# A change to a kernel

A Trainium2 kernel in raw Bass. Each change is traced through the code before it is run; then its result is given, and at the end why.

## The inputs

From the reference program:

~~~python
kernel_name = 'mk_seq_postln_d1_jaxref_r4_5e6651'
_drawn_inputs = setup_inputs
def setup_inputs(seed: int=0):
    np.random.seed(seed)
    _w = jnp.asarray
    def _L0_attn_setup():
        import math
        import jax, jax.numpy as jnp
        import numpy as np
        B, S, DIM, HEADS = (1, 512, 256, 16)
        HEAD_DIM = DIM // HEADS
        key = jax.random.key(seed)
        ks = jax.random.split(key, 6)
        scale = DIM ** (-0.5)
        x = jax.random.normal(ks[0], (B, S, DIM), jnp.float32)
        wq = jax.random.normal(ks[1], (DIM, DIM), jnp.float32) * scale
        wk = jax.random.normal(ks[2], (DIM, DIM), jnp.float32) * scale
        wv = jax.random.normal(ks[3], (DIM, DIM), jnp.float32) * scale
        wo = jax.random.normal(ks[4], (DIM, DIM), jnp.float32) * scale
        pope_bias = -jax.random.uniform(ks[5], (HEADS, HEAD_DIM), jnp.float32) * 3.0
        return {'x': x, 'wq': wq, 'wk': wk, 'wv': wv, 'wo': wo, 'pope_bias': pope_bias}
    _L0_attn_in = _L0_attn_setup()
    def _L0_ffn_setup():
        import math
        import jax, jax.numpy as jnp
        import numpy as np
        D_MODEL = 256
        D_HIDDEN = 1024
        N_EXPERTS = 8
        TOP_K = 2
        CAPACITY_FACTOR = 1.25
        key = jax.random.key(seed)
        ks = jax.random.split(key, 8)
        s = 0.02
        x = jax.random.normal(ks[0], (4, 512, D_MODEL), dtype=jnp.float32)
        router_w = jax.random.normal(ks[1], (D_MODEL, N_EXPERTS), dtype=jnp.float32) * s
        router_b = jnp.zeros((N_EXPERTS,), dtype=jnp.float32)
        w1 = jax.random.normal(ks[2], (N_EXPERTS, D_MODEL, D_HIDDEN), dtype=jnp.float32) * s
        b1 = jnp.zeros((N_EXPERTS, D_HIDDEN), dtype=jnp.float32)
        w2 = jax.random.normal(ks[3], (N_EXPERTS, D_HIDDEN, D_MODEL), dtype=jnp.float32) * s
        b2 = jnp.zeros((N_EXPERTS, D_MODEL), dtype=jnp.float32)
        return {'x': x, 'router_w': router_w, 'router_b': router_b, 'w1': w1, 'b1': b1, 'w2': w2, 'b2': b2}
    _L0_ffn_in = _L0_ffn_setup()
    _d = {'L0_attn_x': _L0_attn_in['x'], 'L0_attn_wq': _L0_attn_in['wq'], 'L0_attn_wk': _L0_attn_in['wk'], 'L0_attn_wv': _L0_attn_in['wv'], 'L0_attn_wo': _L0_attn_in['wo'], 'L0_attn_pope_bias': _L0_attn_in['pope_bias'], 'L0_ffn_router_w': _L0_ffn_in['router_w'], 'L0_ffn_router_b': _L0_ffn_in['router_b'], 'L0_ffn_w1': _L0_ffn_in['w1'], 'L0_ffn_b1': _L0_ffn_in['b1'], 'L0_ffn_w2': _L0_ffn_in['w2'], 'L0_ffn_b2': _L0_ffn_in['b2']}
    _x0 = _d['L0_attn_x']
    _d['L0_attn_x'] = jax.random.normal(jax.random.fold_in(jax.random.key(seed), 1), (4, 1024, 256), dtype=_x0.dtype)
    del _x0
    return _d
def setup_inputs(seed=0):
    import zlib
    import numpy as np
    out = dict(_drawn_inputs(seed))
    spreads = {'L0_ffn_router_b': (0.0, 0.473), 'L0_ffn_b1': (0.0, 0.8), 'L0_ffn_b2': (0.0, 0.4)}
    factors = {}
    for name, (base, spread) in spreads.items():
        noise = np.random.default_rng([zlib.crc32(name.encode()), seed]).standard_normal(out[name].shape)
        drawn = base * np.exp(spread * noise) if base else spread * noise
        out[name] = jnp.asarray(drawn.astype(out[name].dtype))
    for name, factor in factors.items():
        out[name] = (out[name] * factor).astype(out[name].dtype)
    return out
~~~

## The kernel

This version passes the check below. Parts that the changes do not touch are left out, as marked.

~~~python
from contextlib import ExitStack
import concourse.bass as bass
from concourse import mybir
F32 = mybir.dt.float32
F32R = mybir.dt.float32r
BF16 = mybir.dt.bfloat16
I32 = mybir.dt.int32
ALU = mybir.AluOpType
ACT = mybir.ActivationFunctionType
AX = mybir.AxisListType
P = 128
BATCH, SEQ, DIM, HEADS = 4, 1024, 256, 16
HD = DIM // HEADS
EXPERTS, HIDDEN = 8, 1024
TOKENS = BATCH * SEQ
CAP = -(-TOKENS * 5 // (EXPERTS * 4))
SLOTS = EXPERTS * CAP
EPS = 1e-5
PI = 3.1415927410125732
KC = DIM // P
TB = SEQ // P
GH = 4
GROUPS = HEADS // GH
HALF = SEQ // 2
STEPS = 2 * TB
NG = BATCH * GROUPS
NSTEP = NG * STEPS
ROWS = 3 * 2 * HD
BOUND = 60.0
ST = CAP // P
HK = HIDDEN // P
CH = CAP // 2
OOB = 2 * SLOTS
def misc_schedule():
    at = {}
# ... lines 36 to 55 stand in the diff
            put(s0 + t["project"][i], ("project", b, i))
            put(s0 + t["turn"][i], ("turn", b, i))
            put(s0 + t["router"][i], ("router", b, i))
# ... lines 59 to 68 stand in the diff
    jobs = misc_schedule()
    first, last = min(jobs), NSTEP + TAIL[True]["place"] + 1
    number, n = {}, 0
    for s in range(first, last + 1):
        for job in jobs.get(s, ()):
            number[job] = n
            n += 1
    split_d = nc.dram_tensor("split_scratch", (2, BATCH, 2, HEADS, 2 * HD, SEQ), F32).ap()
    disp_d = nc.dram_tensor("dispatched", (SLOTS, DIM), F32).ap()
    x1_d = nc.dram_tensor("x1_scratch", (TOKENS, DIM), F32).ap()
    eo_d = nc.dram_tensor("expert_out", (SLOTS, DIM), F32).ap()
    with ExitStack() as both:
        sb2 = lambda name, shape, dt=F32: both.enter_context(nc.sbuf_tensor(name, shape, dt))
        ident = sb2("ident", [P, P])
        gather_idx = sb2("gather_idx", [P, BATCH * TB, 2], I32)
        gate_w = sb2("gate_w", [P, BATCH * TB, 2])
        attention(nc, jobs, number, first, last, x_d, xT_d, wq_d, wk_d, wv_d, wo_d, bias_d, wr_d,
                  br_d, trig_d, ident_d, tri_d, blocks_d, rev_d, base_d, split_d, disp_d,
                  x1_d, ident, gather_idx, gate_w)
        experts(nc, w1_d, b1_d, w2_d, b2_d, disp_d, x1_d, eo_d, ident, gather_idx, gate_w, out)
def attention(nc, jobs, number, first, last, x_d, xT_d, wq_d, wk_d, wv_d, wo_d, bias_d, wr_d, br_d,
              trig_d, ident_d, tri_d, blocks_d, rev_d, base_d, split_d, disp_d, x1_d,
              ident, gather_idx, gate_w):
    with ExitStack() as ctx:
        sb = lambda name, shape, dt=F32: ctx.enter_context(nc.sbuf_tensor(name, shape, dt))
        sem = lambda name: ctx.enter_context(nc.semaphore(name))
        qtrig = sb("qtrig", [P, 2, SEQ])
        ktrig = sb("ktrig", [P, KC, 2, SEQ])
        wqkv = sb("wqkv", [P, 3, KC, DIM])
        woT = sb("woT", [P, KC, DIM])
        wr = sb("wr", [P, KC, EXPERTS])
        br = sb("br", [P, EXPERTS])
        tri_f = sb("tri_f", [P, P])
        tri = sb("tri", [P, P], BF16)
        ones = sb("ones", [P, P], BF16)
        blocks_f = sb("blocks_f", [P, P])
        blocks = sb("blocks", [P, P], BF16)
        square = sb("square", [P, HALF], BF16)
        ones_col = sb("ones_col", [P, 1])
        rev = sb("rev", [P, TB, EXPERTS])
        slot_base = sb("slot_base", [P, TB, EXPERTS])
        zeros = sb("zeros", [P, DIM])
        ang = sb("ang", [P, 6, KC])
        xT = sb("xT", [P, KC, SEQ])
        raw = sb("raw", [P, HALF])
        soft = sb("soft", [P, HALF])
        emb = sb("emb", [P, 2, HALF])
        split = [sb(f"split{i}", [P, 2, 2, HALF], F32R) for i in range(2)]
# ... lines 117 to 120 left out
        qst = [sb(f"qst{i}", [ROWS + 1, GH, SEQ], F32R) for i in range(2)]
        kst = [sb(f"kst{i}", [ROWS + 1, GH, SEQ], F32R) for i in range(2)]
        val = [sb(f"val{i}", [P, TB, HEADS, HD + 1]) for i in range(2)]
        NPB, NSB = 4, 3
        prob = [sb(f"prob{i}", [P, 2 * HALF]) for i in range(NPB)]
        oraw = sb("oraw", [P, HALF])
        oden = sb("oden", [P, HALF])
        onorm = sb("onorm", [P, HALF])
        aT = sb("aT", [P, KC, SEQ])
        res = sb("res", [P, TB, DIM])
        stats = sb("stats", [P, TB, 6])
        mv = sb("mv", [P, TB, 2])
        lnt = sb("lnt", [P, 5, TB])
        x1T = sb("x1T", [P, 2, KC, P])
        rt = sb("rt", [P, 12, TB, EXPERTS])
        rs = sb("rs", [P, 16, TB])
        mask = sb("mask", [P, TB, EXPERTS], BF16)
        before = sb("before", [P, EXPERTS], BF16)
        scatter_idx = sb("scatter_idx", [P, 2, TB], I32)
        gmax = sb("gmax", [P, 2 * GH * TB])
        gneg = sb("gneg", [P, GH * TB])
        grow = sb("grow", [GH * TB, P], F32R)
# ... lines 143 to 148 stand in the diff
        s_actchain = sem("s_actchain")
        s_angle, s_sin = sem("s_angle"), sem("s_sin")
        s_full, s_free = sem("s_misc_full"), sem("s_misc_free")
        s_abs, s_soft = sem("s_abs"), sem("s_soft")
        s_split = sem("s_split")
        s_store = [sem(f"s_store{i}") for i in range(4)]
        s_square, s_over, s_flag = sem("s_square"), sem("s_over"), sem("s_flag")
        s_fill = [sem(f"s_fill{i}") for i in range(2)]
        s_score, s_exp, s_pv = sem("s_score"), sem("s_exp"), sem("s_pv")
        s_ofree, s_norm, s_aT = sem("s_ofree"), sem("s_onorm"), sem("s_aT")
        s_var, s_rstd, s_x1 = sem("s_var"), sem("s_rstd"), sem("s_x1")
        s_logit, s_gexp, s_mask, s_idx = sem("s_logit"), sem("s_gexp"), sem("s_mask"), sem("s_idx")
# ... lines 161 to 167 stand in the diff
        def tail_at(s, what):
            for b in range(BATCH):
                if s == STEPS * GROUPS * (b + 1) + TAIL[b == BATCH - 1][what]:
                    return b
# ... lines 172 to 183 stand in the diff
            sp.dma_start(ident[:], ident_d).then_inc(s_const, 16)
            sp.dma_start(tri_f[:], tri_d).then_inc(s_const, 16)
            sp.dma_start(blocks_f[:], blocks_d).then_inc(s_const, 16)
            sp.dma_start(rev[:].rearrange("p t e -> p (t e)"), rev_d).then_inc(s_const, 16)
            sp.dma_start(slot_base[:].rearrange("p t e -> p (t e)"), base_d).then_inc(s_const, 16)
            sp.dma_start(res[:], x_d[0]).then_inc(s_res, 16)
            def fill(grp):
                b, h0, par = grp // GROUPS, GH * (grp % GROUPS), grp % 2
                for i in range(4):
                    sp.wait_ge(s_store[i], 32 * (grp // 2 + 1))
                if grp >= 2:
                    sp.wait_ge(s_score, 2 * STEPS * (grp - 1))
                for qk, stack, terms in ((0, qst, (0, 0, 1)), (1, kst, (0, 1, 0))):
                    for r, part in enumerate(terms):
                        sp.dma_start(stack[par][2 * HD * r:2 * HD * (r + 1)].bitcast(F32),
                                     split_d[qk, b, part, h0:h0 + GH].rearrange("h r n -> r h n")
                                     ).then_inc(s_fill[par], 16)
                sp.dma_start(qst[par][ROWS:ROWS + 1].bitcast(F32),
                             zeros[0:GH * SEQ // DIM, :]).then_inc(s_fill[par], 16)
                sp.wait_ge(s_flag, grp // 2 + 1)
                flag = sp.value_load(flags[0:1, grp // 2:grp // 2 + 1], min_val=0, max_val=P)
                with sp.If(flag > 0):
                    sp.wait_ge(g_free, (GEN + 2) * (grp + 1))
                    sp.wait_ge(s_fill[par], 112 * (grp // 2 + 1))
                    sp.dma_start(qst[par][ROWS:ROWS + 1].bitcast(F32),
# ... lines 209 to 211 left out
            def gather_heads(blk):
                b, g, qh = blk // (2 * GROUPS), blk // 2 % GROUPS, blk % 2
                sp.wait_ge(s_norm, blk + 1)
                if b and blk % (2 * GROUPS) == 0:
                    sp.wait_ge(s_full, number["project", b - 1, 3] + 1)
                for j in range(GH):
                    r = (g % 2) * GH * HD + HD * j
                    sp.dma_start(aT[r:r + HD, g // 2, HALF * qh:HALF * (qh + 1)],
                                 onorm[32 * j:32 * j + HD, :]).then_inc(s_aT, 16)
            sp.wait_ge(s_init, 1)
            fill(0)
            fill(1)
            for grp in range(NG):
                b = grp // GROUPS
                if grp:
                    gather_heads(2 * grp - 1)
                if 1 <= grp < NG - 1:
                    fill(grp + 1)
                if grp % GROUPS == 1 and b < BATCH - 1:
                    sp.wait_ge(s_full, number["qk", 2 * b + 1, 3] + 1)
                    sp.dma_start(xT[:], xT_d[b + 1]).then_inc(s_xT, 16)
                if grp % GROUPS == 3 and b:
                    sp.wait_ge(s_scat, 16 * 2 * TB * b)
                    sp.wait_ge(s_x1d, 16 * b)
                    sp.dma_start(res[:], x_d[b]).then_inc(s_res, 16)
                gather_heads(2 * grp)
# ... lines 238 to 249 stand in the diff
                        split_d[qk, b, part, 8 * ct:8 * ct + 8, :, HALF * half:HALF * (half + 1)]
                        .rearrange("h (d t) n -> (h d) t n", t=2),
                        split[u % 2][:, part].bitcast(F32)).then_inc(s_store[i], 16)
            def scatter(b):
                pool.wait_ge(s_x1, b + 1)
                pool.dma_start(x1_d[b * SEQ:(b + 1) * SEQ].rearrange("(t p) d -> p t d", p=P),
                               res[:]).then_inc(s_x1d, 16)
                pool.wait_ge(s_idx, b + 1)
                pool.wait_ge(s_zero, 16)
                for t in range(TB):
                    for k in range(2):
                        pool.indirect_dma_start(
# ... lines 262 to 271 stand in the diff
            pool.wait_ge(s_scat, 16 * 2 * TB * BATCH)
            pool.wait_ge(s_x1d, 16 * BATCH)
        @block.scalar
        def _(act):
            done = [0]
            def chained(ins):
                done[0] += 1
                ins.then_inc(s_actchain, 1)
                act.wait_ge(s_actchain, done[0])
            act.wait_ge(s_angle, 1)
            act.activation(ang[:, 3:5, :], ang[:, 1:3, :], ACT.Sin).then_inc(s_sin, 1)
            act.preload_act_table_set("natural_log_exp_and_others")
            def softplus(u):
                act.wait_ge(s_abs, u + 1)
                chained(act.activation(soft[:], soft[:], ACT.Exp))
                act.activation(soft[:], soft[:], ACT.Ln, bias=1.0).then_inc(s_soft, 1)
            def rstd_guess(b):
                act.wait_ge(s_var, b + 1)
                chained(act.activation(lnt[:, 1, :], lnt[:, 0, :], ACT.Ln))
                act.activation(lnt[:, 2, :], lnt[:, 1, :], ACT.Exp, scale=-0.5).then_inc(s_rstd, 1)
            def gates_exp(b):
                act.wait_ge(s_logit, b + 1)
                act.activation(rt[:, 1], rt[:, 1], ACT.Exp).then_inc(s_gexp, 1)
            for s in range(first, last + 1):
                if 0 <= s < NSTEP:
                    for u in (2 * s, 2 * s + 1):
                        act.wait_ge(s_score, u + 1)
                        if u >= NPB:
                            act.wait_ge(s_pv, (u - NPB) // 2 + 1)
                        act.activation(prob[u % NPB][:], spsum[u % NSB][:].rearrange("p a n -> p (a n)"),
                                       ACT.Exp, scale=HD ** -0.5).then_inc(s_exp, 1)
                for job in jobs_at(s - 1):
                    if job[0] == "qk":
                        softplus(4 * job[1] + job[2])
                if (b := tail_at(s, "rstd")) is not None:
                    rstd_guess(b)
                if (b := tail_at(s, "exp")) is not None:
# ... lines 309 to 315 stand in the diff
            def run(job):
                kind, c, i = (*job, 0)[:3]
# ... lines 318 to 329 stand in the diff
                            tok = P * (2 * i + t)
# ... lines 331 to 336 stand in the diff
                    pe.wait_ge(s_over, c + 1)
# ... lines 338 to 343 stand in the diff
                            ins = pe.matmul(misc[:, DIM * t:DIM * (t + 1)], aT[:, k, tok:tok + P],
                                            woT[:, k, :], start=k == 0, stop=k == KC - 1)
                elif kind == "turn":
                    pe.wait_ge(s_x1, c + 1)
                    for t in range(2):
                        for k in range(KC):
                            ins = pe.transpose(misc[:, P * (KC * t + k):P * (KC * t + k + 1)],
                                               res[:, 2 * i + t, P * k:P * (k + 1)], ident[:])
                elif kind == "router":
                    for t in range(2):
                        for k in range(KC):
                            ins = pe.matmul(misc[:, EXPERTS * t:EXPERTS * (t + 1)], x1T[:, t, k, :],
                                            wr[:, k, :], start=k == 0, stop=k == KC - 1)
                elif kind == "place":
                    pe.wait_ge(s_mask, c + 1)
                    pos = misc[:, 0:TB * EXPERTS].rearrange("p (t e) -> p t e", e=EXPERTS)
                    pe.matmul(pos, tri[:], mask[:], start=True, stop=False)
                    for t in range(TB - 1):
                        pe.matmul(pos[:, t + 1:TB, :], ones[:],
                                  mask[:, t:t + 1, :].to_broadcast((P, TB - 1 - t, EXPERTS)),
                                  start=False, stop=False)
                    ins = pe.matmul(pos, ones[:], before[:].unsqueeze(1).to_broadcast((P, TB, EXPERTS)),
                                    start=False, stop=True)
                ins.then_inc(s_full, 1)
            def general_maxima(grp, jobs_before):
                par = grp % 2
                pe.wait_ge(s_flag, grp // 2 + 1)
                flag = pe.value_load(flags[0:1, grp // 2:grp // 2 + 1], min_val=0, max_val=P)
                with pe.If(flag > 0):
                    pe.wait_ge(s_free, jobs_before)
                    base = (GEN + 2) * grp
                    for j in range(GH):
                        for t in range(TB):
                            for half in range(2):
# ... lines 378 to 380 left out
                                pe.matmul(misc[:], qst[par][0:ROWS, j, P * t:P * (t + 1)],
                                          kst[par][0:ROWS, j, HALF * half:HALF * (half + 1)],
                                          start=True, stop=True).then_inc(g_full, 1)
                    pe.wait_ge(g_free, base + GEN + 1)
                    pe.transpose(misc[0:GH * TB, 0:P], gneg[:], ident[:]).then_inc(g_full, 1)
                    pe.wait_ge(g_row, 16 * (grp + 1))
                with pe.Else():
                    pe.sem_inc(g_full, GEN + 1)
            def scores(s):
                grp, qh, kt = s // STEPS, s // TB % 2, s % TB
                par = grp % 2
                for pair in range(2):
# ... lines 393 to 395 left out
                    for e in range(2):
                        j = 2 * pair + e
                        ins = pe.matmul(spsum[u % NSB][:, e, :], kst[par][:, j, P * kt:P * (kt + 1)],
                                        qst[par][:, j, HALF * qh:HALF * (qh + 1)], start=True, stop=True)
                    ins.then_inc(s_score, 1)
            def values(s):
                grp, kt = s // STEPS, s % TB
                b, h0 = grp // GROUPS, GH * (grp % GROUPS)
# ... lines 404 to 406 left out
                for j in range(GH):
                    ins = pe.matmul(opsum[32 * j:32 * j + HD + 1, :], val[b % 2][:, kt, h0 + j, :],
# ... lines 409 to 412 left out
            for s in range(first, last + 1):
                if 0 <= s < NSTEP:
                    if s % STEPS == 0:
                        grp = s // STEPS
                        pe.wait_ge(s_fill[grp % 2], 112 * (grp // 2 + 1))
                        general_maxima(grp, ran)
                    scores(s)
                for job in jobs_at(s):
                    run(job)
                    ran += 1
                if 0 < s <= NSTEP:
                    if (s - 1) % (STEPS * GROUPS) == 0:
                        b = (s - 1) // (STEPS * GROUPS)
                        pe.wait_ge(s_free, number["v", b, 3] + 1)
                    values(s - 1)
        @block.vector
        def _(dve):
            links = [0]
            def link(ins):
                links[0] += 1
                ins.then_inc(s_chain, 1)
                dve.wait_ge(s_chain, links[0])
            counts = {}
            def tell(ins, s):
# ... lines 437 to 453 stand in the diff
            tell(dve.tensor_scalar(ang[:, 2, :], ang[:, 2, :], PI / 2, None, ALU.add), s_angle)
# ... lines 455 to 461 stand in the diff
                                              ktrig[:, ct, 0, :], ALU.mult, ALU.add))
# ... lines 463 to 487 stand in the diff
                    tell(dve.tensor_copy(val[c % 2][:, 2 * i:2 * i + 2, :, 0:HD],
                                         misc[:].rearrange("p (t h d) -> p t h d", t=2, h=HEADS)), s_free)
                elif kind == "norms":
                    qk, half = i % 2, i // 2
                    tell(dve.tensor_reduce(tops[:, 2 * qk + half:2 * qk + half + 1], misc[:], AX.X,
                                           ALU.max), s_free)
                    if i == 3:
                        for m in range(2):
                            link(dve.tensor_tensor(top2[:, m:m + 1], tops[:, 2 * m:2 * m + 1],
                                                   tops[:, 2 * m + 1:2 * m + 2], ALU.max))
                        link(dve.tensor_tensor(top2[:, 2:3], top2[:, 0:1], top2[:, 1:2], ALU.mult))
                        tell(dve.tensor_scalar(over[:], top2[:, 2:3], BOUND ** 2 * HD, None, ALU.is_gt),
                             s_over)
                elif kind == "count":
                    tell(dve.tensor_copy(flags[0:1, c:c + 1], misc[0:1, 0:1]), s_free)
                    tell_flag()
                elif kind == "project":
                    if i == 0:
                        dve.wait_ge(s_res, 16 * (c + 1))
                    r = res[:, 2 * i:2 * i + 2, :]
                    tell(dve.tensor_tensor(r, misc[:].rearrange("p (t d) -> p t d", t=2), r, ALU.add),
                         s_free)
# ... lines 510 to 512 left out
                    if i == 3:
                        tell(dve.tensor_scalar(lnt[:, 0, :], mv[:, :, 1], EPS, None, ALU.add), s_var)
                elif kind == "turn":
                    tell(dve.tensor_copy(x1T[:].rearrange("p t k n -> p (t k n)"), misc[:]), s_free)
                elif kind == "router":
                    tell(dve.tensor_tensor(
                        rt[:, 0, 2 * i:2 * i + 2, :],
                        misc[:, 0:2 * EXPERTS].rearrange("p (t e) -> p t e", e=EXPERTS),
                        br[:].unsqueeze(1).to_broadcast((P, 2, EXPERTS)), ALU.add), s_free)
                    if i == 3:
                        link(dve.tensor_reduce(rs[:, 0, :], rt[:, 0], AX.X, ALU.max))
                        tell(dve.tensor_tensor(rt[:, 1], rt[:, 0], wide(rs[:, 0, :]), ALU.subtract),
                             s_logit)
                elif kind == "place":
                    tell(dve.tensor_copy(rt[:, 6].rearrange("p t e -> p (t e)"),
                                         misc[:, 0:TB * EXPERTS]), s_free)
                    slots(c)
            def tell_flag():
                tell(dve.memset(top2[:, 0:1], 0.0), s_flag)
            def wide(a):
                return a.unsqueeze(2).to_broadcast((P, TB, EXPERTS))
            def norm(b):
                dve.wait_ge(s_rstd, b + 1)
                newton(dve, link, lnt)
                for t in range(TB):
                    ins = dve.tensor_scalar(res[:, t, :], res[:, t, :], mv[:, t, 0:1], lnt[:, 4, t:t + 1],
                                            ALU.subtract, ALU.mult)
                    if t < TB - 1:
                        link(ins)
                tell(ins, s_x1)
            def top_two(b):
                dve.wait_ge(s_gexp, b + 1)
                link(dve.tensor_reduce(rs[:, 1, :], rt[:, 1], AX.X, ALU.add))
                link(dve.reciprocal(rs[:, 2, :], rs[:, 1, :]))
                link(dve.tensor_tensor(rt[:, 2], rt[:, 1], wide(rs[:, 2, :]), ALU.mult))
                for k in range(2):
# ... lines 549 to 551 left out
                    link(dve.tensor_tensor(rt[:, 7], rt[:, 7], rev[:], ALU.mult))
                    link(dve.tensor_reduce(rs[:, 5, :], rt[:, 7], AX.X, ALU.max))
                    link(dve.tensor_tensor(pick, rt[:, 7], wide(rs[:, 5, :]), ALU.is_equal))
                    if k == 0:
                        link(dve.scalar_tensor_tensor(rt[:, 3].rearrange("p t e -> p (t e)"),
                                                      pick.rearrange("p t e -> p (t e)"), -4.0,
                                                      g.rearrange("p t e -> p (t e)"),
                                                      ALU.mult, ALU.add))
                tell(dve.tensor_tensor(mask[:], rt[:, 4], rt[:, 5], ALU.add), s_mask)
            def slots(b):
                with nc.allow_low_precision(reason="counts of tiles, below 256: exact"):
                    link(dve.tensor_reduce(rs[:, 6, :], mask[:].rearrange("p t e -> p e t"), AX.X, ALU.add))
                    link(dve.tensor_tensor(before[:], before[:], rs[:, 6, :], ALU.add))
                link(dve.tensor_scalar(rt[:, 8], rt[:, 6], float(CAP), None, ALU.is_le))
                link(dve.tensor_tensor(rt[:, 9], rt[:, 6], slot_base[:], ALU.add))
                for k in range(2):
                    link(dve.tensor_tensor(rt[:, 10], rt[:, 4 + k], rt[:, 8], ALU.mult))
                    link(dve.tensor_reduce(rs[:, 7, :], rt[:, 10], AX.X, ALU.add))
                    link(dve.tensor_tensor(rt[:, 11], rt[:, 10], rt[:, 9], ALU.mult))
                    link(dve.tensor_reduce(rs[:, 8, :], rt[:, 11], AX.X, ALU.add))
                    link(dve.tensor_tensor(gate_w[:, TB * b:TB * (b + 1), k], rs[:, 3 + k, :], rs[:, 7, :],
                                           ALU.mult))
                    link(dve.tensor_copy(gather_idx[:, TB * b:TB * (b + 1), k], rs[:, 8, :]))
                    link(dve.tensor_scalar(rs[:, 9, :], rs[:, 7, :], -float(OOB), float(OOB),
                                           ALU.mult, ALU.add))
                    if k == 0:
                        if b:
                            dve.wait_ge(s_scat, 16 * 2 * TB * b)
                    ins = dve.tensor_tensor(scatter_idx[:, k, :], rs[:, 8, :], rs[:, 9, :], ALU.add)
# ... lines 581 to 594 stand in the diff
                with dve.If(flag > 0):
                    full, free = (GEN + 1) * grp, (GEN + 2) * grp
                    for m in range(GEN):
                        dve.wait_ge(g_full, full + m + 1)
                        dve.tensor_reduce(gmax[:, m:m + 1], misc[:], AX.X, ALU.max).then_inc(g_free, 1)
                    dve.wait_ge(g_free, free + GEN)
                    dve.tensor_reduce(gneg[:], gmax[:].rearrange("p (m h) -> p m h", h=2), AX.X, ALU.max,
                                      negate=True).then_inc(g_free, 1)
                    dve.wait_ge(g_full, full + GEN + 1)
                    dve.tensor_copy(grow[:], misc[0:GH * TB, 0:P]).then_inc(g_free, 1)
# ... lines 605 to 624 stand in the diff
    link(dve.tensor_scalar(lnt[:, 3, :], lnt[:, 3, :], -0.5, 1.5, ALU.mult, ALU.add))
    link(dve.tensor_tensor(lnt[:, 4, :], lnt[:, 2, :], lnt[:, 3, :], ALU.mult))
def experts(nc, w1_d, b1_d, w2_d, b2_d, disp_d, x1_d, eo_d, ident, gather_idx, gate_w, out):
    NT = BATCH * TB
    with ExitStack() as ctx:
        sb = lambda name, shape, dt=F32: ctx.enter_context(nc.sbuf_tensor(name, shape, dt))
        sem = lambda name: ctx.enter_context(nc.semaphore(name))
        w1 = [sb(f"w1_{i}", [P, KC, HIDDEN]) for i in range(2)]
        w2 = [sb(f"w2_{i}", [P, HK, DIM]) for i in range(2)]
        b1 = sb("b1", [P, EXPERTS, HK])
        b2 = sb("b2", [P, EXPERTS, DIM])
        rows = [sb(f"rows{i}", [P, ST, DIM]) for i in range(2)]
        xe = [sb(f"xe{i}", [P, KC, CAP]) for i in range(2)]
        hid = [sb(f"hid{i}", [P, HK, CAP]) for i in range(1)]
        eo = [sb(f"eo{i}", [P, ST, DIM]) for i in range(2)]
        NR = 4
        got = [sb(f"got{i}", [P, 2, DIM]) for i in range(NR)]
        x1 = [sb(f"x1_{i}", [P, TB, DIM]) for i in range(2)]
        stats = sb("stats2", [P, TB, 6])
        mv = sb("mv2", [P, TB, 2])
        lnt = sb("lnt2", [P, 5, TB])
        hp = [ctx.enter_context(nc.psum_tensor(f"hp{i}", [P, 2, HALF], F32)) for i in range(2)]
        yp = [ctx.enter_context(nc.psum_tensor(f"yp{i}", [P, HALF], F32)) for i in range(2)]
        tp = [ctx.enter_context(nc.psum_tensor(f"tp{i}", [P, HALF], F32)) for i in range(2)]
        s_bias = sem("s_bias")
        s_w = [sem(f"s_w{i}") for i in range(2)]
        s_rows = [sem(f"s_rows{i}") for i in range(2)]
        s_turn, s_turned = sem("s_turn"), sem("s_turned")
        s_h, s_gelu = sem("s_h"), sem("s_gelu")
        s_y, s_yout = sem("s_y"), sem("s_yout")
        s_eo = [sem(f"s_eo{i}") for i in range(2)]
        s_got = [sem(f"s_got{i}") for i in range(NR)]
        s_x1l = [sem(f"s_x1l{i}") for i in range(2)]
        s_used = sem("s_used")
        s_var, s_rstd, s_done, s_out = sem("s_var2"), sem("s_rstd2"), sem("s_done"), sem("s_out")
        s_chain, s_actchain = sem("s_chain2"), sem("s_actchain2")
        block = ctx.enter_context(nc.Block())
        @block.sync
        def _(sp):
            def load(e):
# ... lines 665 to 667 left out
                sp.dma_start(rows[p][:], disp_d[e * CAP:(e + 1) * CAP].rearrange("(t p) d -> p t d", p=P)
# ... lines 669 to 673 left out
            sp.dma_start(b2[:].rearrange("p e d -> p (e d)"), b2_d.to_broadcast((P, EXPERTS * DIM))
# ... lines 675 to 695 left out
        def _(pool):
            for i in range(2):
                pool.wait_ge(s_eo[i], 16 * EXPERTS // 2)
            for t in range(NT):
                if t >= NR:
                    pool.wait_ge(s_used, t - NR + 1)
                for k in range(2):
                    pool.indirect_dma_start(
                        got[t % NR][:, k, :], None, eo_d,
                        bass.IndirectOffsetOnAxis(ap=gather_idx[:, t, k:k + 1], axis=0),
                        bounds_check=SLOTS - 1, oob_is_err=False).then_inc(s_got[t % NR], 16)
        @block.tensor
        def _(pe):
            turns = 0
            def turn(e):
                nonlocal turns
                pe.wait_ge(s_rows[e % 2], 16 * (e // 2 + 1))
                for t in range(ST):
                    if turns >= 2:
                        pe.wait_ge(s_turned, turns - 1)
                    for k in range(KC):
# ... lines 717 to 720 left out
            turn(0)
            for e in range(EXPERTS):
                pe.wait_ge(s_w[e % 2], 32 * (e // 2 + 1))
                pe.wait_ge(s_turned, ST * (e + 1))
                for m in range(HK):
# ... lines 726 to 728 left out
                    for k in range(KC):
                        for h in range(2):
                            ins = pe.matmul(hp[n % 2][:, h, 0:CH], w1[e % 2][:, k, P * m:P * (m + 1)],
                                            xe[e % 2][:, k, CH * h:CH * (h + 1)],
                                            start=k == 0, stop=k == KC - 1)
                    ins.then_inc(s_h, 1)
                if e + 1 < EXPERTS:
                    turn(e + 1)
                pe.wait_ge(s_gelu, HK * (e + 1))
                for t in range(ST):
# ... lines 739 to 741 left out
                    for m in range(HK):
                        ins = pe.matmul(yp[n % 2][:, 0:DIM], hid[0][:, m, P * t:P * (t + 1)],
# ... lines 744 to 764 left out
        def _(dve):
            links = [0]
            def link(ins):
                links[0] += 1
                ins.then_inc(s_chain, 1)
                dve.wait_ge(s_chain, links[0])
            turns = 0
            def turned(e):
                nonlocal turns
                for t in range(ST):
# ... lines 775 to 777 left out
                    dve.tensor_copy(xe[e % 2][:, :, P * t:P * (t + 1)],
                                    tp[turns % 2][:, 0:DIM].rearrange("p (k n) -> p k n", k=KC)
# ... lines 780 to 783 left out
            for e in range(EXPERTS):
# ... lines 785 to 788 left out
                for t in range(ST):
                    n = ST * e + t
                    dve.wait_ge(s_y, n + 1)
                    dve.tensor_tensor(eo[e % 2][:, t, :], yp[n % 2][:, 0:DIM], b2[:, e, :], ALU.add
                                      ).then_inc(s_yout, 1)
            for b in range(BATCH):
                dve.wait_ge(s_x1l[b % 2], 16 * (b // 2 + 1))
                for t in range(TB):
# ... lines 797 to 799 left out
                    link(dve.scalar_tensor_tensor(row, got[n % NR][:, 0, :], gate_w[:, n, 0:1], row,
                                                  ALU.mult, ALU.add))
                    dve.scalar_tensor_tensor(row, got[n % NR][:, 1, :], gate_w[:, n, 1:2], row,
                                             ALU.mult, ALU.add).then_inc(s_used, 1)
# ... lines 804 to 806 left out
                dve.tensor_scalar(lnt[:, 0, :], mv[:, :, 1], EPS, None, ALU.add).then_inc(s_var, 1)
# ... lines 808 to 810 left out
                for t in range(TB):
                    ins = dve.tensor_scalar(x1[b % 2][:, t, :], x1[b % 2][:, t, :], mv[:, t, 0:1],
                                            lnt[:, 4, t:t + 1], ALU.subtract, ALU.mult)
# ... lines 814 to 817 left out
def kernel(L0_attn_x, L0_attn_wq, L0_attn_wk, L0_attn_wv, L0_attn_wo, L0_attn_pope_bias,
# ... lines 819 to 827 left out
    inv = (10000.0 ** -(np.arange(HD) / HD)).astype(np.float32)
# ... lines 829 to 831 left out
    arrays = {
        "x": np.ascontiguousarray(x.reshape(BATCH, TB, P, DIM).transpose(0, 2, 1, 3)),
        "xT": np.ascontiguousarray(x.reshape(BATCH, SEQ, KC, P).transpose(0, 3, 2, 1)),
# ... lines 835 to 838 left out
        "bias": np.ascontiguousarray(np.asarray(L0_attn_pope_bias).reshape(KC, P).T),
# ... lines 840 to 844 left out
        "b2": np.ascontiguousarray(np.asarray(L0_ffn_b2).reshape(1, EXPERTS * DIM)),
        "trig": np.ascontiguousarray(np.tile(trig, (P // HD, 1, 1))),
        "ident": np.eye(P, dtype=np.float32),
        "tri": np.triu(np.ones((P, P), np.float32)),
        "blocks": np.kron(np.eye(P // HD, dtype=np.float32), np.ones((HD, HD), np.float32)),
# ... lines 850 to 855 left out
    out = nc.dram_tensor("out", (BATCH, SEQ, DIM), F32, kind="ExternalOutput").ap()
# ... lines 857 to 859 left out
~~~

## The check

Each version is built for the chip and then run in the instruction-level simulator with its race detector on. The run must end, and the outputs must be finite and agree with the reference within bounds. A version can fail by a data race, a semaphore race, a deadlock, NaN or inf, wrong values, a read of memory that it has not written, or a refusal by the build. The simulator fills memory that was never written with NaN and refuses most reads of bytes that still belong to an earlier tile.

## Change 1, to the kernel above

~~~diff
--- before.py
+++ after.py
@@ -36,20 +36,19 @@
     def put(s, job):
         at.setdefault(s, []).append(job)
     for i in range(4):
-        put(-10 + 2 * i, ("qk", 0, i))
-        put(-9 + 2 * i, ("v", 0, i))
-        put(-7 + 2 * i, ("norms", 0, i))
+        put(-13 + 3 * i, ("qk", 0, i))
+        put(-12 + 3 * i, ("v", 0, i))
+        put(-10 + 3 * i, ("norms", 0, i))
     put(-1, ("count", 0))
     for grp in range(0, NG - 2, 2):
         c, s0 = grp // 2 + 1, STEPS * grp
         for i in range(4):
-            put(s0 + 6 + 3 * i, ("norms", c, i))
-        for i in range(4):
-            put(s0 + 3 + 3 * i, ("qk", c, i))
-        put(s0 + 16, ("count", c))
+            put(s0 + (2, 5, 10, 13)[i], ("qk", c, i))
+            put(s0 + (5, 9, 14, 17)[i], ("norms", c, i))
+        put(s0 + 18, ("count", c))
         if grp % GROUPS == 2:
             for i in range(4):
-                put(s0 + 2 + 3 * i, ("v", grp // GROUPS + 1, i))
+                put(s0 + STEPS + (4, 7, 12, 15)[i], ("v", grp // GROUPS + 1, i))
     for b in range(BATCH):
         s0, t = STEPS * GROUPS * (b + 1), TAIL[b == BATCH - 1]
         for i in range(4):
@@ -59,10 +58,10 @@
         put(s0 + t["place"], ("place", b))
     return at
 TAIL = {
-    False: dict(project=(6, 7, 9, 10), rstd=11, norm=12, turn=(17, 20, 23, 26), router=(19, 22, 25, 28),
+    False: dict(project=(8, 9, 11, 12), rstd=14, norm=15, turn=(19, 21, 23, 26), router=(20, 22, 25, 28),
                 exp=29, top=30, place=31),
-    True: dict(project=(1, 2, 3, 4), rstd=5, norm=6, turn=(7, 9, 11, 13), router=(8, 10, 12, 14),
-               exp=15, top=16, place=17),
+    True: dict(project=(4, 5, 6, 7), rstd=8, norm=9, turn=(10, 12, 14, 16), router=(11, 13, 15, 17),
+               exp=18, top=19, place=20),
 }
 def build(nc, x_d, xT_d, wq_d, wk_d, wv_d, wo_d, bias_d, wr_d, br_d, w1_d, b1_d, w2_d, b2_d,
           trig_d, ident_d, tri_d, blocks_d, rev_d, base_d, out):
@@ -143,6 +142,9 @@
         spsum = [ctx.enter_context(nc.psum_tensor(f"spsum{i}", [P, 2, HALF], F32)) for i in range(NSB)]
         opsum = ctx.enter_context(nc.psum_tensor("opsum", [P, HALF], F32))
         misc = ctx.enter_context(nc.psum_tensor("misc", [P, HALF], F32))
+        s_wqk, s_trig, s_wv = sem("s_wqk"), sem("s_trig"), sem("s_wv")
+        s_setup, s_sums = sem("s_setup"), sem("s_sums")
+        s_raw, s_hi = sem("s_raw"), sem("s_hi")
         s_const, s_xT, s_res, s_zero = sem("s_const"), sem("s_xT"), sem("s_res"), sem("s_zero")
         s_init = sem("s_init")
         s_chain = sem("s_chain")
@@ -161,7 +163,7 @@
         s_scat, s_x1d = sem("s_scat"), sem("s_x1d")
         g_full, g_free, g_row = sem("s_gen_full"), sem("s_gen_free"), sem("s_gen_row")
         GEN = 2 * GH * TB
-        NCONST = 14
+        NCONST = 8
         block = ctx.enter_context(nc.Block())
         def jobs_at(s):
             return jobs.get(s, ())
@@ -172,12 +174,12 @@
             return None
         @block.sync
         def _(sp):
-            sp.dma_start(wqkv[:, 0], wq_d).then_inc(s_const, 16)
+            sp.dma_start(wqkv[:, 0], wq_d).then_inc(s_wqk, 16)
             sp.dma_start(xT[:], xT_d[0]).then_inc(s_xT, 16)
-            sp.dma_start(wqkv[:, 1], wk_d).then_inc(s_const, 16)
-            sp.dma_start(qtrig[:], trig_d).then_inc(s_const, 16)
-            sp.dma_start(ang[:, 0, :], bias_d).then_inc(s_const, 16)
-            sp.dma_start(wqkv[:, 2], wv_d).then_inc(s_const, 16)
+            sp.dma_start(wqkv[:, 1], wk_d).then_inc(s_wqk, 16)
+            sp.dma_start(ang[:, 0, :], bias_d).then_inc(s_trig, 16)
+            sp.dma_start(qtrig[:], trig_d).then_inc(s_trig, 16)
+            sp.dma_start(wqkv[:, 2], wv_d).then_inc(s_wv, 16)
             sp.dma_start(woT[:], wo_d).then_inc(s_const, 16)
             sp.dma_start(wr[:], wr_d).then_inc(s_const, 16)
             sp.dma_start(br[:], br_d.to_broadcast((P, EXPERTS))).then_inc(s_const, 16)
@@ -238,12 +240,21 @@
             gather_heads(2 * NG - 1)
         @block.gpsimd
         def _(pool):
-            pool.wait_ge(s_init, 1)
-            pool.dma_start(disp_d.rearrange("(p t) d -> p t d", p=P),
-                           zeros[:].unsqueeze(1).to_broadcast((P, SLOTS // P, DIM))).then_inc(s_zero, 16)
+            def clear_slots():
+                pool.wait_ge(s_init, 1)
+                pool.dma_start(disp_d.rearrange("(p t) d -> p t d", p=P),
+                               zeros[:].unsqueeze(1).to_broadcast((P, SLOTS // P, DIM))
+                               ).then_inc(s_zero, 16)
             def store_split(c, i):
                 b, ct, qk, half = c // KC, c % KC, i % 2, i // 2
                 u = 4 * c + i
+                pool.wait_ge(s_raw, u + 1)
+                if u:
+                    pool.wait_ge(s_full, number["norms", (u - 1) // 4, (u - 1) % 4] + 1)
+                pool.tensor_tensor(square[:], raw[:], raw[:], ALU.mult).then_inc(s_square, 1)
+                pool.wait_ge(s_hi, u + 1)
+                pool.tensor_tensor(split[u % 2][:, 1], emb[:], split[u % 2][:, 0].bitcast(F32),
+                                   ALU.subtract).then_inc(s_split, 1)
                 pool.wait_ge(s_split, u + 1)
                 for part in range(2):
                     pool.dma_start(
@@ -262,10 +273,19 @@
                             disp_d, bass.IndirectOffsetOnAxis(ap=scatter_idx[:, k, t:t + 1], axis=0),
                             res[:, t, :], None, bounds_check=SLOTS - 1,
                             oob_is_err=False).then_inc(s_scat, 16)
+            def normalise(blk):
+                pool.wait_ge(s_sums, blk + 1)
+                if blk:
+                    pool.wait_ge(s_aT, 16 * GH * blk)
+                pool.tensor_tensor(onorm[:], oraw[:], oden[:], ALU.mult).then_inc(s_norm, 1)
             for s in range(first, last + 1):
                 for job in jobs_at(s - 2):
                     if job[0] == "qk":
                         store_split(*job[1:])
+                if s == 0:
+                    clear_slots()
+                if TB <= s - 2 <= NSTEP and (s - 2) % TB == 0:
+                    normalise((s - 2) // TB - 1)
                 for job in jobs_at(s):
                     if job[0] == "place":
                         scatter(job[1])
@@ -309,7 +329,6 @@
                     gates_exp(b)
         @block.tensor
         def _(pe):
-            pe.wait_ge(s_const, 16 * (NCONST - 1))
             def begin(job):
                 if number[job]:
                     pe.wait_ge(s_free, number[job])
@@ -318,12 +337,14 @@
                 begin(job)
                 if kind == "qk":
                     ct, qk, half = c % KC, i % 2, i // 2
+                    pe.wait_ge(s_wqk, 32)
                     pe.wait_ge(s_xT, 16 * (c // KC + 1))
                     for k in range(KC):
                         ins = pe.matmul(misc[:], wqkv[:, qk, k, P * ct:P * (ct + 1)],
                                         xT[:, k, HALF * half:HALF * (half + 1)],
                                         start=k == 0, stop=k == KC - 1)
                 elif kind == "v":
+                    pe.wait_ge(s_wv, 16)
                     pe.wait_ge(s_xT, 16 * (c + 1))
                     for t in range(2):
                         for k in range(KC):
@@ -331,6 +352,7 @@
                             ins = pe.matmul(misc[:, DIM * t:DIM * (t + 1)], xT[:, k, tok:tok + P],
                                             wqkv[:, 2, k, :], start=k == 0, stop=k == KC - 1)
                 elif kind == "norms":
+                    pe.wait_ge(s_setup, 1)
                     pe.wait_ge(s_square, 4 * c + i + 1)
                     ins = pe.matmul(misc[:], blocks[:], square[:], start=True, stop=True)
                 elif kind == "count":
@@ -338,6 +360,7 @@
                     ins = pe.matmul(misc[0:1, 0:1], over[:], ones_col[:], start=True, stop=True)
                 elif kind == "project":
                     pe.wait_ge(s_aT, 16 * GH * 2 * GROUPS * (c + 1))
+                    pe.wait_ge(s_const, 16 * NCONST)
                     for t in range(2):
                         for k in range(KC):
                             tok = P * (2 * i + t)
@@ -437,17 +460,12 @@
                 counts[s.name] = counts.get(s.name, 0) + 1
                 ins.then_inc(s, 1)
                 dve.wait_ge(s, counts[s.name])
+            link(dve.memset(ones_col[:], 1.0))
+            link(dve.memset(opsum[:], 0.0))
+            for i in range(2):
+                link(dve.memset(kst[i][ROWS:ROWS + 1].bitcast(F32), 1.0))
             tell(dve.memset(zeros[:], 0.0), s_init)
-            link(dve.memset(opsum[:], 0.0))
-            link(dve.memset(ones[:], 1.0))
-            link(dve.memset(ones_col[:], 1.0))
-            link(dve.memset(before[:], 0.0))
-            for i in range(2):
-                link(dve.memset(val[i][:, :, :, HD:HD + 1], 1.0))
-                link(dve.memset(kst[i][ROWS:ROWS + 1].bitcast(F32), 1.0))
-            dve.wait_ge(s_const, 16 * (NCONST - 1))
-            link(dve.tensor_copy(tri[:], tri_f[:]))
-            link(dve.tensor_copy(blocks[:], blocks_f[:]))
+            dve.wait_ge(s_trig, 32)
             link(dve.tensor_scalar(ang[:, 1, :], ang[:, 0, :], -2 * PI, 0.0, ALU.max, ALU.min))
             link(dve.tensor_scalar(ang[:, 1, :], ang[:, 1, :], PI, None, ALU.add))
             link(dve.scalar_tensor_tensor(ang[:, 2, :], ang[:, 1, :], -1.0, ang[:, 1, :], ALU.mult, ALU.min))
@@ -455,7 +473,7 @@
             dve.wait_ge(s_sin, 1)
             link(dve.tensor_scalar(ang[:, 5, :], ang[:, 3, :], -1.0, None, ALU.mult))
             link(dve.tensor_scalar(ang[:, 4, :], ang[:, 4, :], -1.0, None, ALU.mult))
-            for ct in range(KC):
+            def key_angles(ct):
                 cosb, sinb, nsinb = ang[:, 4, ct:ct + 1], ang[:, 5, ct:ct + 1], ang[:, 3, ct:ct + 1]
                 link(dve.tensor_scalar(ktrig[:, ct, 0, :], qtrig[:, 1, :], nsinb, None, ALU.mult))
                 link(dve.scalar_tensor_tensor(ktrig[:, ct, 0, :], qtrig[:, 0, :], cosb,
@@ -463,25 +481,34 @@
                 link(dve.tensor_scalar(ktrig[:, ct, 1, :], qtrig[:, 0, :], sinb, None, ALU.mult))
                 link(dve.scalar_tensor_tensor(ktrig[:, ct, 1, :], qtrig[:, 1, :], cosb,
                                               ktrig[:, ct, 1, :], ALU.mult, ALU.add))
+            def set_up():
+                for i in range(2):
+                    link(dve.memset(val[i][:, :, :, HD:HD + 1], 1.0))
+                link(dve.memset(ones[:], 1.0))
+                link(dve.memset(before[:], 0.0))
+                dve.wait_ge(s_const, 16 * NCONST)
+                link(dve.tensor_copy(tri[:], tri_f[:]))
+                tell(dve.tensor_copy(blocks[:], blocks_f[:]), s_setup)
             def split_unit(c, i):
                 ct, qk, half = c % KC, i % 2, i // 2
                 u = 4 * c + i
                 dve.wait_ge(s_soft, u + 1)
-                link(dve.scalar_tensor_tensor(raw[:], raw[:], 0.0, soft[:], ALU.max, ALU.add))
-                tell(dve.tensor_tensor(square[:], raw[:], raw[:], ALU.mult), s_square)
+                tell(dve.scalar_tensor_tensor(raw[:], raw[:], 0.0, soft[:], ALU.max, ALU.add), s_raw)
                 table = qtrig[:] if qk == 0 else ktrig[:, ct]
+                if u:
+                    dve.wait_ge(s_split, u)
                 link(dve.tensor_tensor(emb[:], raw[:].unsqueeze(1).to_broadcast((P, 2, HALF)),
                                        table[:, :, HALF * half:HALF * (half + 1)], ALU.mult))
                 if u >= 2:
                     v = u - 2
                     dve.wait_ge(s_store[v % 4], 32 * (v // 4 + 1))
-                link(dve.tensor_copy(split[u % 2][:, 0], emb[:]))
-                tell(dve.tensor_tensor(split[u % 2][:, 1], emb[:], split[u % 2][:, 0].bitcast(F32),
-                                       ALU.subtract), s_split)
+                tell(dve.tensor_copy(split[u % 2][:, 0], emb[:]), s_hi)
             def read_out(job):
                 kind, c, i = (*job, 0)[:3]
                 dve.wait_ge(s_full, number[job] + 1)
                 if kind == "qk":
+                    if u := 4 * c + i:
+                        dve.wait_ge(s_square, u)
                     tell(dve.tensor_copy(raw[:], misc[:]), s_free)
                     tell(dve.scalar_tensor_tensor(soft[:], raw[:], -1.0, raw[:], ALU.mult, ALU.min), s_abs)
                 elif kind == "v":
@@ -581,14 +608,14 @@
                     if k == 0:
                         link(ins)
                 tell(ins, s_idx)
-            def head_outputs(blk):
+            def read_outputs(blk):
                 dve.wait_ge(s_pv, TB * (blk + 1))
+                if blk:
+                    dve.wait_ge(s_norm, blk)
                 tell(dve.tensor_copy(oraw[:], opsum[:]), s_ofree)
+            def sums(blk):
                 link(dve.stream_shuffle(oden[:], oraw[:], [HD] * 32))
-                link(dve.reciprocal(oden[:], oden[:]))
-                if blk:
-                    dve.wait_ge(s_aT, 16 * GH * blk)
-                tell(dve.tensor_tensor(onorm[:], oraw[:], oden[:], ALU.mult), s_norm)
+                tell(dve.reciprocal(oden[:], oden[:]), s_sums)
             def general_maxima(grp):
                 dve.wait_ge(s_flag, grp // 2 + 1)
                 flag = dve.value_load(flags[0:1, grp // 2:grp // 2 + 1], min_val=0, max_val=P)
@@ -605,20 +632,26 @@
                     dve.wait_ge(g_free, free + GEN + 2)
                 with dve.Else():
                     dve.sem_inc(g_free, GEN + 2)
+            key_angles(0)
             for s in range(first, last + 1):
+                if 0 < s <= NSTEP and s % TB == 0:
+                    read_outputs(s // TB - 1)
                 if 0 <= s < NSTEP and s % STEPS == 0:
                     general_maxima(s // STEPS)
+                for job in jobs_at(s):
+                    read_out(job)
                 for job in jobs_at(s - 2):
                     if job[0] == "qk":
                         split_unit(*job[1:])
+                if s == first + 3:
+                    set_up()
+                    key_angles(1)
                 if (b := tail_at(s, "norm")) is not None:
                     norm(b)
                 if (b := tail_at(s, "top")) is not None:
                     top_two(b)
-                for job in jobs_at(s):
-                    read_out(job)
-                if 0 < s <= NSTEP and s % TB == 0:
-                    head_outputs(s // TB - 1)
+                if TB <= s - 2 <= NSTEP and (s - 2) % TB == 0:
+                    sums((s - 2) // TB - 1)
 def newton(dve, link, lnt):
     link(dve.tensor_tensor(lnt[:, 3, :], lnt[:, 2, :], lnt[:, 2, :], ALU.mult))
     link(dve.tensor_tensor(lnt[:, 3, :], lnt[:, 3, :], lnt[:, 0, :], ALU.mult))
~~~

### Trace

**Step 1. The diff, hunk by hunk.**
- `misc_schedule`: block 0's `qk`, `v`, `norms` jobs move to -13+3i, -12+3i, -10+3i. Later `qk`/`norms`/`count`/`v` offsets change.
- `TAIL`: both rows get later offsets.
- Semaphores: `s_wqk`, `s_trig`, `s_wv`, `s_setup`, `s_sums`, `s_raw`, `s_hi` are added; `NCONST` goes from 14 to 8.
- SP: five loads move off `s_const` to the new semaphores.
- GpSimd: `clear_slots` moves to s == 0; `store_split` gains the square and the low-part subtraction; `normalise` is added.
- PE: the start-up wait on `s_const` goes; waits on `s_wqk`, `s_wv`, `s_setup` and (in `project`) `s_const` come in.
- DVE set-up: memsets are reordered; `set_up` and `key_angles(ct)` become functions; `split_unit` loses the square and the subtraction.
- DVE `read_out` for `qk` waits on `s_square`; `head_outputs` becomes `read_outputs` plus `sums`.
- DVE main loop: reordered, with `set_up()` and `key_angles(1)` called at `s == first + 3`.

**Step 2. The load counts.** Does 16 * `NCONST` = 128 match the loads left on `s_const`? They are woT, wr, br, ident, tri_f, blocks_f, rev and slot_base: eight. `s_wqk` gets two (32), `s_trig` two (32), `s_wv` one (16). Each wait asks for the full total, which is the only value the Trainium skill's DMA page accepts as "all landed". These counts agree.

**Step 3. The job numbers at the start.** `first = min(jobs)` = -13. List order within a step follows the `put` calls, so i=0's `norms` at -10 precedes i=1's `qk` at -10.
- s=-13: qk0, number 0
- s=-12: v0, number 1
- s=-10: norms0, number 2; qk1, number 3
- s=-9: v1, number 4
- s=-7: norms1, number 5; qk2, number 6
- s=-1: norms3, then count

`s_full` rises by one per job in PE order, so it reaches 3 only when norms0 has run.

**Step 4. DVE before the loop.** The queue does the memsets, `s_init`, waits `s_trig` 32, makes the angles, tells `s_angle`, and waits `s_sin`. ACT's first instructions wait `s_angle` 1 and increment `s_sin`. Then `key_angles(0)` reads `qtrig` (covered by 32 on `s_trig`) and `ang[:, 3:6]`. Nothing in this prologue needs the PE, and it ends.

**Step 5. First trips, s=-13 to -11.**
- s=-13: PE runs qk0 after `s_wqk` 32 and `s_xT` 16, giving `s_full` = 1. DVE `read_out(qk0)` waits 1, copies `raw`, tells `s_free` (1) and `s_abs` (1).
- s=-12: PE runs v0 after `s_free` 1 and `s_wv` 16, giving `s_full` = 2. DVE copies into `val`, columns 0:HD, giving `s_free` = 2. ACT, handling jobs at s-1 = -13, waits `s_abs` 1 and gives `s_soft` = 1.
- s=-11: DVE `split_unit(0, 0)` waits `s_soft` 1, finishes `raw`, tells `s_raw` = 1, makes `emb`, copies the high part, tells `s_hi` = 1. GpSimd `store_split(0, 0)` waits `s_raw` 1, writes `square` (`s_square` = 1), waits `s_hi` 1, subtracts (`s_split` = 1), waits `s_split` 1, and starts the two stores.

Is `emb` or `split` read by GpSimd before DVE finished it? `pool.wait_ge(s_hi, u + 1)` follows both writes, because the copy comes after the linked `emb` write. The operands are all SBUF, so the rule against GpSimd touching PSUM is not met. So far everything moves.

**Step 6. Step s=-10 on the PE.** The first job there is norms0. `begin` waits `s_free` 2, which stands. Then comes the new line `pe.wait_ge(s_setup, 1)`, ahead of `pe.wait_ge(s_square, 1)` and the matmul with `blocks`. Who increments `s_setup`? The only increment printed is in `set_up`: `tell(dve.tensor_copy(blocks[:], blocks_f[:]), s_setup)`. So the PE stays here until DVE has executed `set_up`, and `s_full` stays at 2.

**Step 7. Step s=-10 on DVE.** When does DVE execute it? The loop body in order is:
- `read_outputs`, guarded by 0 < s, skipped;
- `general_maxima`, guarded by 0 <= s, skipped;
- `for job in jobs_at(s): read_out(job)`;
- `split_unit` for jobs at s-2;
- `if s == first + 3: set_up()`.

`first + 3` = -13 + 3 = -10, the same step that holds norms0. The third item runs first: `read_out(("norms", 0, 0))` executes `dve.wait_ge(s_full, number[job] + 1)`, which asks for 3. The DVE queue is one in-order stream, so `set_up` is behind that wait.

The PE needs `s_setup` 1, which DVE issues after `s_full` 3. DVE needs `s_full` 3, which the PE issues after `s_setup` 1. Can anything else lift either one? `s_full` is incremented by `ins.then_inc(s_full, 1)` at the end of `run` alone; `general_maxima` uses `g_full`. `s_setup` has a single increment. Neither depends on timing, so the cycle is closed on every schedule.

**Step 8. Does an earlier call of `set_up` exist?** The diff calls `key_angles(0)` before the loop, but `set_up` only in the guarded branch. An `s` of -11 or -12 does not meet the guard. Moving the block's old preamble into `set_up` removed the unconditional copy of `blocks` from before the loop, so nothing else can supply it.

**Step 9. Remaining places, briefly.**
- ACT and GpSimd are stalled behind the same point: qk1 never runs, so `s_abs` stays at 1.
- The `s_square` wait in `read_out(qk1)` asks for 1 and would be met.
- `square` reuse: GpSimd waits for the previous norms' `s_full` before rewriting. That is ordered by completion of the matmul.
- `raw` rewrite by `qk` waits `s_square` u; DVE's own `emb` read is complete before `s_hi`, which it awaited.
- `onorm` moves to GpSimd: `s_sums` covers `oden`, and `oraw` was told earlier. The rewrite of `oraw` waits `s_norm`, so that pair is ordered.
- `gather_heads` still waits `s_norm` for `onorm`, and the next write waits `s_aT`.
- `before` and `ones` are written in `set_up`, well ahead of `place`.

None of these produces an earlier fault.

**Step 10. Weighing.** The accesses before s=-10 are ordered by semaphores, those listed in Step 5 among them, and no illegal operand is visible in the hunks. The fault reached first is the cycle of Steps 6 and 7, between `pe.wait_ge(s_setup, 1)` and DVE's wait for `s_full` 3. It is certain from the printed lines, and stops the kernel at its third job. The forecast is a hang, with no output produced.

Verdict before the run: it deadlocks (chance of passing: 3 in 100).

### Result

The version deadlocked.

~~~text
DeadlockException: Deadlock detected!
simulate(): machine quiescent with 16 timeline(s) still parked — deadlock:
  core 0 I-1298: parked on SemWait { wait: SyncWait { sync_type: semaphore, id: 118, ant_name: Some("s_abs"), wait_mode: sem_ge_imm, wait_value: Some(2), wait_reg: None }, receive_overhead_ns: 8 }
  core 0 I-2992: parked on SemWait { wait: SyncWait { sync_type: semaphore, id: 103, ant_name: Some("s_setup"), wait_mode: sem_ge_imm, wait_value: Some(1), wait_reg: None }, receive_overhead_ns: 12 }
  core 0 I-71: parked on SemWait { wait: SyncWait { sync_type: semaphore, id: 122, ant_name: Some("s_store1"), wait_mode: sem_ge_imm, wait_value: Some(32), wait_reg: None }, receive_overhead_ns: 0 }
  core 0 I-734: parked on SemWait { wait: SyncWait { sync_type: semaphore, id: 105, ant_name: Some("s_raw"), wait_mode: sem_ge_imm, wait_value: Some(2), wait_reg: None }, receive_overhead_ns: 8 }
[cut]
~~~

## Trying a fix

Steps 6 and 7 found it: I-2992 is the PE parked on `s_setup` 1; `s_abs` 2, `s_raw` 2 and `s_store1` 32 follow; the message is cut. `set_up` must precede DVE's norms read. If flagged, `read_outputs` before `general_maxima` closes a like cycle; that order is restored.

~~~diff
--- before.py
+++ after.py
@@ -635,8 +635,8 @@
             key_angles(0)
             for s in range(first, last + 1):
+                if 0 <= s < NSTEP and s % STEPS == 0:
+                    general_maxima(s // STEPS)
                 if 0 < s <= NSTEP and s % TB == 0:
                     read_outputs(s // TB - 1)
-                if 0 <= s < NSTEP and s % STEPS == 0:
-                    general_maxima(s // STEPS)
                 for job in jobs_at(s):
                     read_out(job)
@@ -644,5 +644,5 @@
                     if job[0] == "qk":
                         split_unit(*job[1:])
-                if s == first + 3:
+                if s == first + 2:
                     set_up()
                     key_angles(1)
~~~

At s = -11 DVE has no job to read; `set_up` stands behind `split_unit(0, 0)`, whose wait for `s_soft` 1 needs no norms job, and itself waits for the 128 of `s_const`, all issued by SP before any wait. `s_setup` then precedes norms0. The swap restores the old order of maxima and output reads. The risk is a second fault hidden until now in the handshakes `s_split`, `s_hi` and `s_sums` or in the new job offsets; recounted, no step divisible by `TB` holds two jobs, so a pass is likely. Chance of passing: 86 in 100.

The patched version passed the check.

The pass confirms that the start-up cycle is gone; the patched version was not run on a chip. The move of `set_up()` cures the fault and adds no wait; `set_up()` and `key_angles(1)` now stand one step earlier in DVE's queue, ahead of its read of the first `norms` job. The swap was not tested alone, and the result does not show that any `flag > 0` branch ran. By the code the swap removes the flagged cycle: DVE's maxima no longer stand behind a wait on `s_pv` for `values(s - 1)`, which the PE issues only after its own maxima.

## Why change 1 failed

The deciding rule is a cycle of semaphore waits on in-order queues. It comes from the code; the Trainium skill's PSUM page calls VectorE's queue strict FIFO. Before the change, `blocks` was copied ahead of the loop and `head_outputs` came last in DVE's step, so neither the start-up cycle nor the flagged one was there. A chip would hang too.

The trace in hindsight. Steps 6 and 7 decided it. Step 9's "`s_abs` stays at 1" agrees with the printed wait for 2. Its list leaves out the swapped order of `read_outputs` and `general_maxima`, which matters only where a flag is set and comes later than the start-up cycle.

Step 1 is false in "both rows get later offsets" as a whole: in the False row `exp=29, top=30, place=31` are unchanged, as are the last two entries of `turn` and the last three of `router`. This does not touch the verdict.

The result settles that the start-up cycle stops the run. Since the patched version passed the check, Step 9's orderings raised no report in the simulator; that settles nothing about the chip.

To carry over. When one-time set-up is moved from before a software-pipelined loop into one of its steps, and a consumer gains a wait on it, check that the set-up precedes, in its own engine's order, every wait that needs that consumer's result.
